# A change to a kernel

A Trainium2 kernel in raw Bass. Each change is traced through the code before it is run; then its result is given, and at the end why.

## The inputs

From the reference program:

~~~python
kernel_name = 'mk_recurrent_d1_jaxref_r8_8d5eb6'
~~~

The reference program's inputs, by name, type and shape:

~~~text
L0_attn_hidden_states: float32 [2, 1024, 512]
L0_attn_W_in: float32 [2048, 512]
L0_attn_conv_w: float32 [1024, 4]
L0_attn_conv_b: float32 [1024]
L0_attn_W_x: float32 [64, 1024]
L0_attn_W_dt: float32 [1024, 32]
L0_attn_b_dt: float32 [1024]
L0_attn_A_log: float32 [1024, 16]
L0_attn_D: float32 [1024]
L0_attn_W_out: float32 [512, 1024]
L0_ffn_gate_w: float32 [512, 8]
L0_ffn_expert_w: float32 [8, 512, 512]
~~~

## The kernel

This version passes the check below. Parts that the changes do not touch are left out, as marked.

~~~python
from contextlib import ExitStack
import concourse.bass as bass
from concourse import mybir
F32 = mybir.dt.float32
I32 = mybir.dt.int32
ALU = mybir.AluOpType
ACT = mybir.ActivationFunctionType
AX_X = mybir.AxisListType.X
P = 128
BATCH, SEQ, H = 2, 1024, 512
D_IN, N, K, R, E = 1024, 16, 4, 32, 8
TOK = BATCH * SEQ
TC = 512
NCH = TOK // TC
PER_ROW = SEQ // TC
NT = D_IN // P
HK = H // P
TT = TC // P
NG = 4
NQ = N // NG
CH = P // NG
NR = P // CH
UNITS = NR * NQ
# ... lines 24 to 28 left out
QUADS = NQ * TILES
RING = 4
REP = 16 * NR
RT = SEQ // P
SLOTS = 2 * RT + E - 1
ROWS = SLOTS * P
# ... lines 35 to 41 stand in the diff
    return SLOT_STEPS.get(NT * (c % PER_ROW) + t, (None, None))
def early_x(c, t):
# ... lines 44 to 48 left out
def on_pool(m):
    return m % NQ in POOL_QUADS.get(m // NQ % (PER_ROW * NT), ())
def dve_pairs(m):
    return m - pool_pairs(m)
def kept_states(m):
    c, rest = divmod(m, NQ * NT)
    kept = 2 * NQ * NT * ((c + 1) // 2)
    return kept + (2 * rest if c % PER_ROW < PER_ROW - 1 else 0)
def scan_moe(nc, x, wx_in, wg_in, wdt_in, wxp, wring, gate_w, means, a_log, conv_w, conv_b, d_skip,
             token_ids, route_consts, bc_dram, rep_rows, xn_rows, xnT_rows, order, slot_rows, s_rows, out):
    with ExitStack() as ctx:
# ... lines 60 to 63 left out
        def sem(name):
            return ctx.enter_context(nc.semaphore(name))
        xnT = sb("xnT", 2, HK, TC)
        w_out = sb("w_out", NT, H)
        drive = sb("drive", RING, NR, TC)
        rep = sb("rep", 2, NR, 2, TC)
# ... lines 70 to 80 left out
        b_all, c_all = sb("b_all", NQ, TC), sb("c_all", NQ, TC)
# ... lines 82 to 93 left out
        a_neg = sb("a_neg", NT * UNITS)
        cw, cb, dsk = sb("cw", NT * K), sb("cb", NT), sb("dsk", NT)
        ident = sb("ident", P)
# ... lines 97 to 104 left out
        ident_i, stats, mv = spare[0][:, 0:P], spare[1][:, 0:96], spare[1][:, 96:128]
        stats, mv = stats.rearrange("p (k f) -> p k f", f=6), mv.rearrange("p (k f) -> p k f", f=2)
        nv, nl, nr, nt_, m1 = (spare[1][:, 128 + 16 * k:144 + 16 * k] for k in range(5))
        logit, rank, cmp_ = (spare[2][:, 128 * k:128 * (k + 1)].rearrange("p (t e) -> p t e", e=E) for k in range(3))
        first, both, pos = (spare[0][:, 128 * k:128 * (k + 1)].rearrange("p (t e) -> p t e", e=E) for k in (1, 2, 3))
# ... lines 110 to 113 left out
        before, ones, slot_no = consts[:, 0:P], consts[:, P:2 * P], consts[:, 2 * P:2 * P + SLOTS]
        r1, r2, e1, e2, e_no = (spare[3][:, lo:lo + n] for lo, n in ((288, 16), (304, 16), (320, 16), (336, 16), (352, BATCH * SLOTS)))
        logit_T, past = res, res[:, 0:BATCH * SLOTS * E].rearrange("p (b j e) -> p b j e", j=SLOTS, e=E)
        x_in = rep[:, :, :, :, :].rearrange("p a r k t -> p (a r k) t")
        x_w = drive[:, 0:2, :, :].rearrange("p s r t -> p (s r) t")
        later_xnT = xy[:, 1, :, :].rearrange("p (c k) t -> p c k t", k=HK)
        second = [x_slot[:, :], xT_slot[:, :, :].rearrange("p k m -> p (k m)"), y_slot[:, :], res[:, :]]
        sc = ps("sc_ps", NR, TC)
        y_ps, x_ps, dt_ps, f_ps = ps("y_ps", TC), ps("x_ps", TC), ps("dt_ps", TC), ps("f_ps", TC)
        def x_bank(j):
            return (x_ps[:, :], sc[:, 2, :], sc[:, 3, :])[j % 3] if j < NT else x_ps[:, :]
        def padded(j):
            if j >= NT or j % 3 == 0:
                return x_pad[:, :]
            return drive[:, 1 + j % 3, 0:2, :].rearrange("p r t -> p (r t)")[:, 0:TC + K - 1]
        def out_bank(c, i):
            if c < NCH - 1:
                return x_ps[:, :] if i % 2 == 0 else f_ps[:, :]
            return (x_ps[:, :], dt_ps[:, :], f_ps[:, :], sc[:, 0, :])[i]
        def gate_bank(c, t):
            return x_ps if t == NT - 1 and c < NCH - 1 else dt_ps
        def residual(c, i):
            return w_ring[:, 1, i, :] if c < NCH - 1 else b_all[:, i, :]
        def xn_part(c, h):
# ... lines 138 to 143 stand in the diff
        s_wdt = sem("s_wdt")
        s_dtu = sem("s_dtu")
        s_wr = [sem(f"s_wr{s}") for s in range(2)]
# ... lines 147 to 153 stand in the diff
        s_res = [sem(f"s_res{c}") for c in range(NCH)]
        s_out = [sem(f"s_out{i}") for i in range(TT)]
        id_zero, id_ok = sem("id_zero"), sem("id_ok")
        stack_ok = sem("stack_ok")
        a_exp, a_ok = sem("a_exp"), sem("a_ok")
        dve_link, act_link = sem("dve_link"), sem("act_link")
# ... lines 160 to 162 left out
        lgT_mm, lgT_ok, lg_mm = sem("lgT_mm"), sem("lgT_ok"), sem("lg_mm")
        lg_d, lg_e = sem("lg_d"), sem("lg_e")
        pick_ok, pos_mm = sem("pick_ok"), sem("pos_mm")
        slot_ok, prob_ok = sem("slot_ok"), sem("prob_ok")
        tok_zero = sem("tok_zero")
        s_zero, s_xn = sem("s_zero"), sem("s_xn")
        s_scat, s_list = [sem(f"s_scat{b}") for b in range(BATCH)], sem("s_list")
# ... lines 170 to 184 left out
        decay_ok, drive_ok, scan_ok = sem("decay_ok"), sem("drive_ok"), sem("scan_ok")
# ... lines 186 to 192 left out
        x_t = x.rearrange("(n p) h -> n p h", p=P)
# ... lines 194 to 196 left out
        def column(t, q, r):
            return t * UNITS + q * NR + r
        def low_done(eng, m):
            if on_pool(m):
                eng.wait_ge(pool_ok, pool_pairs(m + 1))
# ... lines 202 to 216 stand in the diff
                             (cw[:, :], conv_w), (cb[:, :], conv_b), (dsk[:, :], d_skip),
                             (mean_w[0:SSM, :], means), (tok_ids[:, :], token_ids),
                             (consts[:, :], route_consts)):
                sp.dma_start(dst, src).then_inc(s_const, 16)
            for g in range(1, NCH):
                for i in range(TT):
                    sp.dma_start(x_in[:, g * TT + i, :], x_t[g * TT + i]).then_inc(s_x[g], 16)
# ... lines 224 to 235 left out
            for b in range(BATCH):
                sp.dma_start(order[b].rearrange("(p j) o -> p (j o)", p=P),
                             slot_tok[:, SLOTS * b:SLOTS * (b + 1)]).then_inc(s_zero, 16)
            for k in range(16):
                sp.wait_ge(xn_ok, k + 1)
                sp.dma_start(xn_rows[P * k:P * (k + 1), :], x_in[:, k, :]).then_inc(s_xn, 16)
# ... lines 242 to 244 left out
            def load_order(b):
                sp.wait_ge(s_scat[b], 16 * 2 * RT)
# ... lines 247 to 249 left out
            def load_expert(b, j):
# ... lines 251 to 254 left out
                row = sp.value_load(e_row[0:1, SLOTS * b + j:SLOTS * b + j + 1], min_val=0, max_val=P * (E - 1))
# ... lines 256 to 260 left out
            def spread(k):
                sp.wait_ge(s_dtu, 16 * (k + 1))
                if k >= 2:
                    sp.wait_ge(decay_ok, UNITS * (k - 1))
                    drives_done(sp, NQ * (k - 1))
# ... lines 266 to 272 stand in the diff
            def spread_rows(c, q, k, dst, done):
                rows = bc_dram[c, k:k + N, :].rearrange("(o g q) t -> q o g t", o=1, q=NQ)[q]
                sp.dma_start(dst[:, q, :], rows.broadcast_to([CH, NG, TC])).then_inc(done[q], 16)
            def spread_b(c, q):
                if q == 0:
                    sp.wait_ge(s_bc0, 16 * (c + 1))
                if c:
                    drives_done(sp, NQ * (NT * c - 1) + q + 1)
                spread_rows(c, q, 0, b_all, s_b)
            def spread_c(c, q):
                if c:
                    m = NQ * (NT * c - 1) + q
# ... lines 285 to 296 left out
            def load_residual(c):
                rows = x[TC * c:TC * (c + 1), :].rearrange("(i p) h -> p i h", p=P)
                if c == NCH - 1:
                    drives_done(sp, QUADS)
                    sp.dma_start(b_all[:, :, :], rows).then_inc(s_res[c], 16)
# ... lines 302 to 304 left out
                sp.dma_start(w_ring[:, 1, :, :], rows).then_inc(s_res[c], 16)
# ... lines 306 to 313 left out
            for n in range(TILES):
# ... lines 315 to 317 left out
                if n == 3:
                    for half in range(2):
                        sp.dma_start(w_out[:, HK * half:HK * (half + 1), :], wring[E + half]).then_inc(s_wo, 16)
# ... lines 321 to 371 left out
        def _(pool):
            pool.memset(ident_i[:, :], 0.0).then_inc(id_zero, 1)
            pool.wait_ge(id_zero, 1)
            pool.affine_select(out=ident[:, :], in_=ident_i[:, :], compare_op=ALU.not_equal, fill=1.0, base=0,
                               pattern=[[-1, P]], channel_multiplier=1).then_inc(id_ok, 1)
            pool.memset(slot_tok[:, :], 0).then_inc(tok_zero, 1)
            def put_in_order(b, lo, hi):
                for k in range(RT * b + lo, RT * b + hi):
                    for row in (row1, row2):
# ... lines 381 to 388 stand in the diff
            def gather_slot(b, j):
                if j is None:
# ... lines 391 to 400 left out
            def gather_pairs(c, lo, hi):
                b = c // PER_ROW
                if lo == 0:
# ... lines 404 to 406 left out
                for i in range(lo, hi):
# ... lines 408 to 413 left out
            def drives(m):
# ... lines 415 to 424 left out
                pool.tensor_tensor(drive[:, m % RING, :, :], rep[:, n % 2, :, 1, :],
                                   b_all[:, q:q + 1, :].broadcast_to([P, NR, TC]), ALU.mult).then_inc(drive_ok, 1)
            def low_products(m):
# ... lines 428 to 431 left out
                pool.wait_ge(scan_ok, NR * m + 2)
# ... lines 433 to 436 left out
                pool.tensor_tensor(drive[:, m % RING, 0:2, :], drive[:, m % RING, 0:2, :],
                                   c_all[:, q:q + 1, :].broadcast_to([P, 2, TC]), ALU.mult).then_inc(pool_ok, 1)
# ... lines 439 to 445 left out
            for n in range(TILES):
# ... lines 447 to 450 left out
                added = c - 1 if (c and even and t == 1) or (not even and t == NT - 1) else None
                drives(NQ * n + 2)
# ... lines 453 to 468 stand in the diff
                put_in_order(*puts_at(n, 2))
                if added is not None:
# ... lines 471 to 473 left out
                drives(NQ * n + 5)
                low_products(NQ * n + 3)
# ... lines 476 to 485 left out
                add_residual(NCH - 1, i)
        @block.scalar
# ... lines 488 to 494 stand in the diff
                ins.then_inc(act_link, 1)
                act.wait_ge(act_link, links[0])
            def copy_transposed(tiles):
                for k in tiles:
                    act.wait_ge(tr_mm, k + 1)
                    c, j = divmod(k, TT)
                    to = xnT[:, c, :, :] if c < 2 else later_xnT[:, c - 2, :, :]
                    act.copy(to[:, :, P * j:P * (j + 1)],
                             sc[:, k % 2, :].rearrange("p (k t) -> p k t", k=HK)).then_inc(tr_ev, 1)
            def copy_x(j):
                c, t = divmod(j, NT)
                kept = j - 2 if j < NT else j
                if kept > 0:
                    act.wait_ge(conv_ok, kept)
                    act.wait_ge(halo_ok, kept)
                pad = halo[:, t, :] if c % PER_ROW else no_halo[:, :]
                act.activation(padded(j)[:, 0:K - 1], pad, ACT.Copy).then_inc(pad_ok, 1)
                act.wait_ge(x_mm, j + 1)
                act.copy(padded(j)[:, K - 1:], x_bank(j)).then_inc(x_ev, 1)
                act.wait_ge(pad_ok, j + 1)
                act.wait_ge(x_ev, j + 1)
                act.activation(x_bank(j), padded(j)[:, 0:TC], ACT.Identity, scale=cw[:, t * K:t * K + 1],
                               bias=cb[:, t:t + 1]).then_inc(tap_ok, 1)
                act.activation(halo[:, t, :], padded(j)[:, TC:TC + K - 1], ACT.Copy).then_inc(halo_ok, 1)
            def silu_x(j):
                c, t = divmod(j, NT)
                act.wait_ge(conv_ok, j + 1)
                act.activation(xy[:, c % 2, t, :], xy[:, c % 2, t, :], ACT.Silu).then_inc(x_ok, 1)
# ... lines 523 to 544 stand in the diff
                if k:
                    act.wait_ge(dt_ok, k)
                act.activation(t_e[:, :], dt_ps[:, :], ACT.Abs).then_inc(abs_ok, 1)
                act.wait_ge(abs_ok, k + 1)
                act.activation(t_e[:, :], t_e[:, :], ACT.Exp, scale=-1.0).then_inc(exp_ok, 1)
# ... lines 550 to 552 left out
            def keep_dt(k):
# ... lines 554 to 556 left out
                act.copy(dt, dt_ps[:, :]).then_inc(dt_cp, 1)
            def keep_states(m, h):
                n, q = divmod(m, NQ)
# ... lines 560 to 562 left out
                lo = column(t, q, 2 * h)
                if h == 0 and on_pool(m):
                    last = drive[:, m % RING, 0:2, TC - 1]
                else:
                    last = sc[:, 2 * h:2 * h + 2, TC - 1]
                act.activation(state[:, lo:lo + 2], last, ACT.Copy).then_inc(state_ok, 1)
            def decays(m, h):
                n, q = divmod(m, NQ)
                if n >= TILES:
                    return
                t = n % NT
                if m:
                    if h:
                        act.wait_ge(high_ok, m)
                    elif on_pool(m - 1):
                        act.wait_ge(scan_ok, NR * (m - 1) + 2)
                    else:
                        act.wait_ge(low_ok, dve_pairs(m))
# ... lines 581 to 588 stand in the diff
                                   scale=a_neg[:, lo:lo + 1]).then_inc(decay_ok, 1)
            def copy_slot_T(b, j):
# ... lines 591 to 598 left out
                act.copy(xT_slot[:, :, :], f_ps[:, :].rearrange("p (k t) -> p k t", k=HK)).then_inc(xt_ev, 1)
            def copy_slot_y(b, j):
# ... lines 601 to 608 left out
                act.copy(y_slot[:, :], f_ps[:, :]).then_inc(f_ev, 1)
# ... lines 610 to 615 left out
            def copy_out(c, i):
# ... lines 617 to 619 left out
                act.copy(moe[:, i, :], x_ps[:, :]).then_inc(s_ev, 1)
# ... lines 621 to 630 left out
            def diagonal(n):
                if n:
                    act.wait_ge(skip_mm, n)
                act.activation(diag[:, :], ident[:, :], ACT.Copy, scale=dsk[:, n % NT:n % NT + 1]).then_inc(diag_ok, 1)
# ... lines 635 to 647 left out
            def silu_moe(c, lo, hi):
                act.wait_ge(comb_ok, TT * c + hi)
                act.activation(moe[:, lo:hi, :], moe[:, lo:hi, :], ACT.Silu).then_inc(moe_ok, hi - lo)
# ... lines 651 to 655 left out
            def rms_root(c):
                act.wait_ge(mean_mm, c + 1)
                link(act.activation(t_w[0:SSM, :], x_ps[0:SSM, :], ACT.Ln, bias=eps[0:SSM, 0:1]))
                act.activation(t_w[0:SSM, :], t_w[0:SSM, :], ACT.Exp, scale=-0.5).then_inc(ssm_r, 1)
# ... lines 660 to 673 stand in the diff
                b, even = c // PER_ROW, c % PER_ROW == 0
                first_slot, second_slot = slots_at(c, t)
                left_slot = slots_at((n - 1) // NT, (n - 1) % NT)[1] if n else None
# ... lines 677 to 683 stand in the diff
                    keep_dt(n + 1)
                copy_slot_y(b, left_slot)
# ... lines 686 to 693 left out
                decays(m + 1, 0)
                if early is not None:
                    copy_x(NT * (c + 1) + early)
                decays(m + 1, 1)
# ... lines 698 to 702 left out
                decays(m + 2, 0)
# ... lines 704 to 730 left out
                elif n + 2 < TILES:
                    softplus(n + 2)
                decays(m + 4, 0)
# ... lines 734 to 738 left out
        def _(dve):
            links = [0]
            def link(ins):
                links[0] += 1
                ins.then_inc(dve_link, 1)
                dve.wait_ge(dve_link, links[0])
            def newton(v, r, t):
                link(dve.tensor_tensor(t, v, r, ALU.mult))
                link(dve.tensor_tensor(t, t, r, ALU.mult))
                link(dve.tensor_scalar(t, t, -0.5, 1.5, ALU.mult, ALU.add))
                link(dve.tensor_tensor(r, r, t, ALU.mult))
            dve.memset(dt_in[:, :], 1.0).then_inc(dve_link, 1)
# ... lines 751 to 764 stand in the diff
                dve.wait_ge(dve_link, links[0])
                dve.tensor_scalar(nv[:, lo:hi], mv[:, lo:hi, 1], LN_EPS, None, ALU.add).then_inc(ln_v, 1)
            def normalise(tiles):
                for k in tiles:
                    dve.tensor_scalar(x_in[:, k, :], x_in[:, k, :], mv[:, k, 0:1], nr[:, k:k + 1],
                                      ALU.subtract, ALU.mult).then_inc(xn_ok, 1)
# ... lines 771 to 791 stand in the diff
                    if e:
                        dve.tensor_tensor(cmp_[:, :, 0:e], logit[:, :, e:e + 1].broadcast_to([P, 16, e]),
                                          logit[:, :, 0:e], ALU.is_gt).then_inc(dve_link, 1)
                        links[0] += 1
                    dve.tensor_tensor(cmp_[:, :, e:E], logit[:, :, e:e + 1].broadcast_to([P, 16, E - e]),
                                      logit[:, :, e:E], ALU.is_ge).then_inc(dve_link, 1)
                    links[0] += 1
                    dve.wait_ge(dve_link, links[0])
                    link(dve.tensor_tensor(rank[:, :, :], rank[:, :, :], cmp_[:, :, :], ALU.add))
                if hi < E:
                    return
                link(dve.tensor_tensor(logit[:, :, :], logit[:, :, :],
                                       m1.rearrange("p (t o) -> p t o", o=1).broadcast_to([P, 16, E]),
                                       ALU.subtract))
                dve.sem_inc(lg_d, 1)
                link(dve.tensor_scalar(first[:, :, :], rank[:, :, :], 1.0, None, ALU.is_le))
                link(dve.tensor_scalar(both[:, :, :], rank[:, :, :], 2.0, None, ALU.is_le))
# ... lines 809 to 816 stand in the diff
                    link(dve.tensor_tensor(ah[:, :, j, :], ah[:, :, j - 1, :], in_tile[:, :, j - 1, :], ALU.add))
                link(dve.tensor_tensor(count[:, :, :], ah[:, :, RT - 1, :], in_tile[:, :, RT - 1, :], ALU.add))
                link(dve.tensor_scalar(tiles[:, :, :], count[:, :, :], 0.0, None, ALU.is_gt))
                for j in range(1, RT):
# ... lines 821 to 823 left out
                for e in range(1, E):
                    link(dve.tensor_tensor(tile0[:, :, e], tile0[:, :, e - 1], tiles[:, :, e - 1], ALU.add))
                link(dve.tensor_tensor(tile1[:, :, :], tile0[:, :, :], tiles[:, :, :], ALU.add))
                link(dve.tensor_tensor(pos[:, :, :], ahead[:, :, :], earlier, ALU.add))
                for b in range(BATCH):
                    link(dve.scalar_tensor_tensor(out=pos[:, RT * b:RT * (b + 1), :],
                                                  in0=tile0[:, b:b + 1, :].broadcast_to([P, RT, E]), scalar=float(P),
                                                  in1=pos[:, RT * b:RT * (b + 1), :], op0=ALU.mult, op1=ALU.add))
                link(dve.tensor_tensor(both[:, :, :], both[:, :, :], first[:, :, :], ALU.subtract))
                for pick, r, row in ((first, r1, row1), (both, r2, row2)):
                    link(dve.tensor_tensor(sel[:, :, :], pick[:, :, :], pos[:, :, :], ALU.mult))
                    link(dve.tensor_reduce(r, sel[:, :, :], AX_X, ALU.add))
                    link(dve.tensor_copy(row[:, :], r))
                for b in range(BATCH):
                    link(dve.tensor_tensor(past[:, b, :, :], tile1[:, b:b + 1, :].broadcast_to([P, SLOTS, E]),
# ... lines 839 to 843 left out
                dve.sem_inc(slot_ok, 1)
            def route_weights():
                dve.wait_ge(lg_e, 1)
                for pick, e_sum in ((first, e1), (both, e2)):
                    link(dve.tensor_tensor(sel[:, :, :], pick[:, :, :], logit[:, :, :], ALU.mult))
                    link(dve.tensor_reduce(e_sum, sel[:, :, :], AX_X, ALU.add))
                link(dve.tensor_tensor(r1, e1, e2, ALU.add))
                link(dve.reciprocal(r1, r1))
                link(dve.tensor_tensor(p1[:, :], e1, r1, ALU.mult))
                dve.tensor_tensor(p2[:, :], e2, r1, ALU.mult).then_inc(prob_ok, 1)
            def convolve(j):
                c, t = divmod(j, NT)
                dve.wait_ge(tap_ok, j + 1)
                if c == 1:
                    dve.wait_ge(s_stage, 16 * (NCH - 2))
                    dve.wait_ge(lgT_mm, 1)
                if c >= 2:
                    dve.wait_ge(o_mm, TT * (c - 1))
                for k in range(1, K):
                    tap = dve.scalar_tensor_tensor(out=x_bank(j) if k < K - 1 else xy[:, c % 2, t, :], in0=padded(j)[:, k:k + TC],
                                                   scalar=cw[:, t * K + k:t * K + k + 1], in1=x_bank(j),
                                                   op0=ALU.mult, op1=ALU.add)
                    if k < K - 1:
# ... lines 867 to 880 stand in the diff
                dve.wait_ge(ln_ok, k + 1)
                link(dve.scalar_tensor_tensor(out=dt_ps[:, :], in0=dt_ps[:, :], scalar=0.0, in1=t_e[:, :],
                                              op0=ALU.max, op1=ALU.add))
                link(dve.scalar_tensor_tensor(out=dt_ps[:, :], in0=t_w[:, :], scalar=-1.0, in1=dt_ps[:, :],
                                              op0=ALU.add, op1=ALU.subtract))
                dve.tensor_tensor(dt_ps[:, :], t_l[:, :], dt_ps[:, :], ALU.subtract).then_inc(sp_ok, 1)
                dve.wait_ge(sp_ok, k + 1)
                dve.wait_ge(x_ok, k + 1)
                if k:
                    dve.wait_ge(s_dtu, 16 * k)
                dve.tensor_tensor(u, dt_ps[:, :], xy[:, c % 2, t, :], ALU.mult).then_inc(dt_ok, 1)
# ... lines 892 to 898 stand in the diff
                    dve.wait_ge(state_ok, kept_states(m - NQ * NT) + h + 1)
                for r in (2 * h, 2 * h + 1):
                    lo = column(t, q, r)
                    to = drive[:, m % RING, r, :] if h == 0 and on_pool(m) else sc[:, r, :]
                    dve.wait_ge(decay_ok, NR * m + r + 1)
                    dve.tensor_tensor_scan(to, sc[:, r, :], drive[:, m % RING, r, :],
                                           state[:, lo:lo + 1] if follows else 0.0,
                                           ALU.mult, ALU.add).then_inc(scan_ok, 1)
            def products(m, h):
                n, q = divmod(m, NQ)
                c, t = divmod(n, NT)
                dve.wait_ge(scan_ok, NR * m + 2 * h + 2)
                if t == 0:
                    dve.wait_ge(s_c[q], 16 * (c + 1))
                dve.tensor_tensor(drive[:, m % RING, 2 * h:2 * h + 2, :], sc[:, 2 * h:2 * h + 2, :],
                                  c_all[:, q:q + 1, :].broadcast_to([P, 2, TC]),
                                  ALU.mult).then_inc(high_ok if h else low_ok, 1)
            def low(m):
                scans(m, 0)
                if not on_pool(m):
                    products(m, 0)
            def high(m):
                scans(m, 1)
                products(m, 1)
            def gate_tile(n):
                c, t = divmod(n, NT)
                dve.wait_ge(sum_ok, NQ * (n + 1))
                dve.wait_ge(g_ok, n + 1)
                dve.tensor_tensor(xy[:, c % 2, t, :], y_ps[:, :], gate[:, :], ALU.mult).then_inc(gated, 1)
            def combine(c):
                for i in range(TT):
                    k = TT * c + i
                    dve.wait_ge(scaled, k + 1)
                    dve.scalar_tensor_tensor(out=moe[:, i, :], in0=second[i], scalar=p2[:, k:k + 1], in1=moe[:, i, :],
                                             op0=ALU.mult, op1=ALU.add).then_inc(comb_ok, 1)
            def out_tile(c, i):
# ... lines 935 to 940 left out
                dve.tensor_tensor(moe[:, i, :], s_part, moe[:, i, :], ALU.mult).then_inc(o_mul, 1)
            def rms(c):
                dve.wait_ge(ssm_r, c + 1)
                r, mean, tmp = t_w[0:SSM, :], x_ps[0:SSM, :], t_l[0:SSM, :]
                link(dve.scalar_tensor_tensor(out=mean, in0=mean, scalar=RMS_EPS, in1=r, op0=ALU.add, op1=ALU.mult))
                link(dve.tensor_tensor(mean, mean, r, ALU.mult))
                link(dve.scalar_tensor_tensor(out=tmp, in0=mean, scalar=-3.0, in1=r, op0=ALU.add, op1=ALU.mult))
                if c:
                    dve.wait_ge(s_bc0, 16 * c)
# ... lines 950 to 966 stand in the diff
                early, late = early_x(c, t), late_x(c, t)
                chunk_end = t == NT - 1 and c < NCH - 1
# ... lines 969 to 978 stand in the diff
                    step_sizes(n + 1)
                low(m + 1)
                if early is not None:
                    convolve(NT * (c + 1) + early)
                if after_odd and t == 2:
                    out_tile(c - 1, 3)
                high(m + 1)
                low(m + 2)
                if after_odd and t == 1:
                    out_tile(c - 1, 0)
                high(m + 2)
                if late is not None:
                    convolve(NT * (c + 1) + late)
# ... lines 992 to 996 left out
                low(m + 3)
# ... lines 998 to 1014 left out
        def _(pe):
            pe.wait_ge(id_ok, 1)
            def transposes(tiles):
                for k in tiles:
                    pe.wait_ge(xn_ok, k + 1)
                    if k >= 2:
                        pe.wait_ge(tr_ev, k - 1)
                    for h in range(HK):
                        last = pe.transpose(sc[:, k % 2, P * h:P * (h + 1)], x_in[:, k, P * h:P * (h + 1)],
                                            ident[:, :])
                    last.then_inc(tr_mm, 1)
            def router_logits():
                for h in range(HK):
                    for c in range(NCH):
                        last = pe.matmul(f_ps[CH * c:CH * (c + 1), :], w_gate[:, h, :],
                                         xn_part(c, h), start=(h == 0), stop=(h == HK - 1))
                last.then_inc(lgT_mm, 1)
# ... lines 1032 to 1043 stand in the diff
                c, t = divmod(j, NT)
                for h in range(HK):
                    last = pe.matmul(x_bank(j), w(h), xnT[:, c % 2, h, :],
                                     start=(h == 0), stop=(h == HK - 1))
                last.then_inc(x_mm, 1)
            def next_x(j):
# ... lines 1050 to 1052 left out
                if t == 0:
# ... lines 1054 to 1058 left out
                    elif c >= 2:
                        pe.wait_ge(o_mul, TT * (c - 1))
                project_x(j, lambda h: w_x[:, h, :])
            def add_ssm(c, t):
                pe.wait_ge(x_ok, NT * c + t + 1)
                mm = pe.matmul(dt_ps[0:SSM, :], w_ssm[:, t, :], xy[:, c % 2, t, :], start=(t == 0), stop=(t == NT - 1))
                if t == NT - 1:
                    mm.then_inc(ssm_mm, 1)
            def means_of(c):
                pe.wait_ge(sq_ok, c + 1)
                pe.wait_ge(x_ok, NT * (c + 1))
                pe.matmul(x_ps[0:SSM, :], mean_w[0:SSM, :], t_e[0:SSM, :], start=True, stop=True).then_inc(mean_mm, 1)
            def step_sizes(k):
                c, t = divmod(k, NT)
                if t == 0:
                    pe.wait_ge(dtin_ok, c + 1)
                if k:
                    pe.wait_ge(dt_ok, k)
                    pe.wait_ge(dt_cp, k)
                if k >= 2:
                    pe.wait_ge(g_ok, k - 1)
                pe.wait_ge(s_wdt, 16)
                pe.matmul(dt_ps[:, :], w_dt[:, t, :], dt_in[:, :], start=True, stop=True).then_inc(dt_mm, 1)
# ... lines 1082 to 1095 left out
            def turn_slot(b, j):
# ... lines 1097 to 1104 left out
                for h in range(HK):
                    last = pe.transpose(f_ps[:, P * h:P * (h + 1)], x_slot[:, P * h:P * (h + 1)], ident[:, :])
                last.then_inc(xt_mm, 1)
            def expert(b, j):
# ... lines 1109 to 1114 left out
                for h in range(HK):
                    last = pe.matmul(f_ps[:, :], xT_slot[:, h, :], w_ring[:, j % 2, h, :],
                                     start=(h == 0), stop=(h == HK - 1))
                last.then_inc(f_mm, 1)
            def skip(n):
# ... lines 1120 to 1123 left out
                pe.matmul(y_ps[:, :], diag[:, :], xy[:, c % 2, t, :], start=True, stop=False).then_inc(skip_mm, 1)
            def sums(m):
                low_done(pe, m)
                pe.wait_ge(high_ok, m + 1)
                for r in range(NR):
                    last = pe.matmul(y_ps[CH * r:CH * (r + 1), :], stack[:, :], drive[:, m % RING, r, :],
                                     start=False, stop=(m % NQ == NQ - 1))
                last.then_inc(sum_ok, 1)
            def out_tile(c, i, lo=0, hi=NT):
# ... lines 1133 to 1135 left out
                pe.wait_ge(gated, NT * c + hi)
# ... lines 1137 to 1148 left out
                elif lo == 0:
                    if i == 0:
                        pe.wait_ge(s_ev, TT * (b + 1))
                    elif i == 1:
                        pe.wait_ge(g_ok, TILES)
                    elif i == 2:
# ... lines 1155 to 1158 left out
                for t in range(lo, hi):
                    last = pe.matmul(bank, xy[:, c % 2, t, P * i:P * (i + 1)], w_out[:, t, :],
                                     start=(t == 0), stop=(t == NT - 1))
                if hi == NT:
                    last.then_inc(o_mm, 1)
            transposes(range(TT))
            pe.wait_ge(s_const, 16 * 9)
            pe.wait_ge(s_xw, 16)
            pe.wait_ge(tr_ev, TT)
            for t in range(NT):
# ... lines 1169 to 1187 stand in the diff
                m = NQ * n
                b, even = c // PER_ROW, c % PER_ROW == 0
# ... lines 1190 to 1193 left out
                if chunk_end:
                    step_sizes(n + 1)
# ... lines 1196 to 1253 left out
    for lo, count in ((0, R), (R, N), (R + N, N)):
# ... lines 1255 to 1293 left out
~~~

## The check

Each version is built for the chip and then run in the instruction-level simulator with its race detector on. The run must end, and the outputs must be finite and agree with the reference within bounds. A version can fail by a data race, a semaphore race, a deadlock, NaN or inf, wrong values, a read of memory that it has not written, or a refusal by the build. The simulator fills memory that was never written with NaN and refuses most reads of bytes that still belong to an earlier tile.

## Change 1, to the kernel above

~~~diff
--- before.py
+++ after.py
@@ -35,7 +35,6 @@
 POOL_QUADS = {k: (0, 1, 2) if 1 < k < 14 else () for k in range(16)}
 SLOT_STEPS = {2: (None, 0), 3: (1, 2), 4: (3, 4), 5: (5, 6), 6: (7, 8), 7: (9, 10),
               8: (11, 12), 9: (13, 14), 10: (15, 16), 11: (17, 18), 12: (19, 20), 13: (21, 22)}
-TURNS = {2: range(4, 6), 3: range(6, 8), 4: range(8, 10), 5: range(10, 12), 6: range(12, 14), 7: range(14, 16)}
 EARLY_X = {3: 1, 4: 3, 5: 5, 6: 7}
 LATE_X = {2: 0, 3: 2, 4: 4, 5: 6}
 def slots_at(c, t):
@@ -138,6 +137,7 @@
             return xnT[:, c, h, :] if c < 2 else later_xnT[:, c - 2, h, :]
         first_ok = sem("first_ok")
         s_const = sem("s_const")
+        s_x0 = [sem(f"s_x0_{i}") for i in range(TT)]
         s_x = [sem(f"s_x{g}") for g in range(NCH)]
         s_xw = sem("s_xw")
         s_wx, s_wg = sem("s_wx"), sem("s_wg")
@@ -147,7 +147,7 @@
         s_bc0 = sem("s_bc0")
         s_b = [sem(f"s_b{q}") for q in range(NQ)]
         s_c = [sem(f"s_c{q}") for q in range(NQ)]
-        s_rep = [sem(f"s_rep{a}") for a in range(2)]
+        s_rep = [[sem(f"s_rep{a}_{h}") for h in range(2)] for a in range(2)]
         s_wo = sem("s_wo")
         s_stage, s_xnT = sem("s_stage"), sem("s_xnT")
         s_ev, s_keep, s_s = sem("s_ev"), sem("s_keep"), sem("s_s")
@@ -202,15 +202,16 @@
             else:
                 eng.wait_ge(low_ok, dve_pairs(m + 1))
         def drives_done(eng, count):
-            eng.wait_ge(first_ok, 1)
+            eng.wait_ge(first_ok, 2)
             if count > 1:
                 eng.wait_ge(drive_ok, count - 1)
         def rep_landed(eng, k):
-            eng.wait_ge(s_rep[k % 2], REP * (k // 2 + 1))
+            for h in range(2):
+                eng.wait_ge(s_rep[k % 2][h], REP // 2 * (k // 2 + 1))
         @block.sync
         def _(sp):
             for i in range(TT // 2):
-                sp.dma_start(x_in[:, i, :], x_t[i]).then_inc(s_x[0], 16)
+                sp.dma_start(x_in[:, i, :], x_t[i]).then_inc(s_x0[i], 16)
             sp.dma_start(x_w[:, :, :].rearrange("p t (k m) -> p t k m", k=HK),
                          wx_in.rearrange("t p k m -> p t k m")).then_inc(s_xw, 16)
             for dst, src in ((a_neg[:, :], a_log), (w_ssm[:, :, :], wxp), (w_gate[:, :, :], gate_w),
@@ -266,7 +267,7 @@
                 for r in range(NR):
                     rows = rep_rows[k % 2, CH * r:CH * (r + 1), :].rearrange("c (o f) -> c o f", o=1)
                     sp.dma_start(rep[:, k % 2, r, :, :].rearrange("p k t -> p (k t)"),
-                                 rows.broadcast_to([CH, NG, 2 * TC])).then_inc(s_rep[k % 2], 16)
+                                 rows.broadcast_to([CH, NG, 2 * TC])).then_inc(s_rep[k % 2][r // 2], 16)
             def store_rows(c):
                 sp.wait_ge(dtin_ok, c + 1)
                 sp.dma_start(bc_dram[c], dt_in[R:R + 2 * N, :]).then_inc(s_bc0, 16)
@@ -381,8 +382,10 @@
                         pool.indirect_dma_start(order[b][:, :], bass.IndirectOffsetOnAxis(ap=row[:, k:k + 1], axis=0),
                                                 tok_ids[:, k:k + 1], None).then_inc(s_scat[b], 16)
             def puts_at(n, q):
-                if n < 2:
-                    return 0, NQ * n + q, NQ * n + q + 1
+                if n == 0:
+                    return 0, (0, 0, 1, 3)[q], (0, 1, 3, 4)[q]
+                if n == 1:
+                    return 0, NQ + q, NQ + q + 1
                 if n < 6 and q in (0, 2):
                     return 1, 2 * (n - 2) + q // 2, 2 * (n - 2) + q // 2 + 1
                 return 0, 0, 0
@@ -453,16 +456,16 @@
                 low_products(NQ * n)
                 if after_odd or after_even:
                     gather_pairs(c - 1, 0, 2)
-                if n == 0:
-                    pool.wait_ge(slot_ok, 1)
-                    pool.wait_ge(s_const, 16 * 9)
-                    pool.wait_ge(s_zero, 16 * BATCH)
                 put_in_order(*puts_at(n, 0))
                 gather_slot(b, second_slot)
                 drives(NQ * n + 3)
                 low_products(NQ * n + 1)
                 if after_odd or after_even:
                     gather_pairs(c - 1, 2, TT)
+                if n == 0:
+                    pool.wait_ge(slot_ok, 1)
+                    pool.wait_ge(s_const, 16 * 9)
+                    pool.wait_ge(s_zero, 16 * BATCH)
                 put_in_order(*puts_at(n, 1))
                 drives(NQ * n + 4)
                 low_products(NQ * n + 2)
@@ -488,7 +491,7 @@
         def _(act):
             links = [0]
             for i in range(TT // 2, TT):
-                act.dma_start(x_in[:, i, :], x_t[i]).then_inc(s_x[0], 16)
+                act.dma_start(x_in[:, i, :], x_t[i]).then_inc(s_x0[i], 16)
             act.preload_act_table_set(LNEXP)
             def link(ins):
                 links[0] += 1
@@ -523,22 +526,23 @@
             act.wait_ge(ln_v, 1)
             link(act.activation(nl[:, 0:TT], nv[:, 0:TT], ACT.Ln))
             act.activation(nr[:, 0:TT], nl[:, 0:TT], ACT.Exp, scale=-0.5).then_inc(ln_r, 1)
+            copy_transposed(range(TT))
             act.wait_ge(s_const, 16 * 9)
             act.activation(a_neg[:, :], a_neg[:, :], ACT.Exp).then_inc(a_exp, 1)
-            copy_transposed(range(TT))
-            copy_x(0)
-            copy_x(1)
+            for t in range(3):
+                copy_x(t)
             act.wait_ge(ln_v, 2)
             link(act.activation(nl[:, TT:], nv[:, TT:], ACT.Ln))
             act.activation(nr[:, TT:], nl[:, TT:], ACT.Exp, scale=-0.5).then_inc(ln_r, 1)
             act.preload_act_table_set(SILU)
             silu_x(0)
-            for t in range(2, NT):
+            silu_x(1)
+            for t in range(3, NT):
                 copy_x(t)
-                copy_transposed(TURNS[t])
+                if t == NT - 1:
+                    copy_transposed(range(TT, 6))
                 silu_x(t - 1)
-            act.wait_ge(lgT_mm, 1)
-            act.copy(logit_T[:, :], f_ps[:, :]).then_inc(lgT_ok, 1)
+            copy_transposed(range(6, 10))
             silu_x(NT - 1)
             def softplus(k):
                 act.wait_ge(dt_mm, k + 1)
@@ -581,8 +585,8 @@
                     keep_states(m - 1, h)
                     if (m - 1) // (NQ * NT) % PER_ROW < PER_ROW - 1:
                         act.wait_ge(state_ok, kept_states(m - 1) + h + 1)
-                if q == 0 and h == 0:
-                    rep_landed(act, n)
+                if q == 0:
+                    act.wait_ge(s_rep[n % 2][h], REP // 2 * (n // 2 + 1))
                 for r in (2 * h, 2 * h + 1):
                     lo = column(t, q, r)
                     act.activation(sc[:, r, :], rep[:, n % 2, r, 0, :], ACT.Exp,
@@ -660,14 +664,18 @@
             rms(0)
             act.preload_act_table_set(LNEXP)
             rms_root(0)
+            copy_transposed(range(10, 16))
             softplus(0)
             keep_dt(0)
+            act.wait_ge(lgT_mm, 1)
+            act.copy(logit_T[:, :], f_ps[:, :]).then_inc(lgT_ok, 1)
             keep_rows(0)
-            act.wait_ge(lg_d, 1)
-            act.activation(logit[:, :, :], logit[:, :, :], ACT.Exp).then_inc(lg_e, 1)
             softplus(1)
             act.wait_ge(a_ok, 1)
             decays(0, 0)
+            decays(0, 1)
+            act.wait_ge(lg_d, 1)
+            act.activation(logit[:, :, :], logit[:, :, :], ACT.Exp).then_inc(lg_e, 1)
             for n in range(TILES):
                 c, t = divmod(n, NT)
                 m = NQ * n
@@ -677,7 +685,8 @@
                 early, late, left = early_x(c, t), late_x(c, t), late_x(c, t - 1)
                 chunk_end = t == NT - 1 and c < NCH - 1
                 rms_tile = t == NT - 2 and c < NCH - 1
-                decays(m, 1)
+                if n:
+                    decays(m, 1)
                 if chunk_end:
                     softplus(n + 1)
                 elif t < NT - 1:
@@ -751,14 +760,16 @@
             dve.memset(no_halo[:, :], 0.0).then_inc(dve_link, 1)
             dve.memset(eps[:, :], RMS_EPS).then_inc(dve_link, 1)
             links[0] += 3
-            def variances(chunks):
-                for g in chunks:
+            def spreads(g):
+                if g:
                     dve.wait_ge(s_x[g], 16 * TT)
-                    for k in range(g * TT, (g + 1) * TT):
-                        dve.bn_stats(stats[:, k, :], x_in[:, k, :]).then_inc(dve_link, 1)
-                        links[0] += 1
+                for k in range(g * TT, (g + 1) * TT):
+                    if g == 0:
+                        dve.wait_ge(s_x0[k], 16)
+                    dve.bn_stats(stats[:, k, :], x_in[:, k, :]).then_inc(dve_link, 1)
+                    links[0] += 1
+            def variances(lo, hi):
                 dve.wait_ge(dve_link, links[0])
-                lo, hi = chunks[0] * TT, (chunks[-1] + 1) * TT
                 for k in range(lo, hi):
                     dve.bn_aggr(mv[:, k, :], stats[:, k, :]).then_inc(dve_link, 1)
                     links[0] += 1
@@ -771,21 +782,19 @@
             def roots(count, lo, hi):
                 dve.wait_ge(ln_r, count)
                 newton(nv[:, lo:hi], nr[:, lo:hi], nt_[:, lo:hi])
-            variances([0])
+            spreads(0)
+            variances(0, TT)
             roots(1, 0, TT)
             normalise(range(TT))
             dve.wait_ge(id_ok, 1)
             link(dve.tensor_reduce(stack[:, :], ident[:, :].rearrange("p (c g) -> p c g", g=NG), AX_X, ALU.add))
             dve.sem_inc(stack_ok, 1)
-            dve.wait_ge(a_exp, 1)
-            dve.tensor_scalar(a_neg[:, :], a_neg[:, :], -1.0, None, ALU.mult).then_inc(a_ok, 1)
-            variances(list(range(1, NCH)))
             per_chunk, per_row = "p (c j) e -> p c j e", "p (b j) e -> p b j e"
             def route_ranks(lo, hi):
                 if lo == 0:
                     dve.wait_ge(lg_mm, 1)
                     link(dve.tensor_copy(logit[:, :, :].rearrange(per_chunk, j=TT),
-                                         sc[:, 3, :].rearrange("p (j c f) -> p c j f", c=NCH, f=CH)[:, :, :, 0:E]))
+                                         y_ps[:, :].rearrange("p (j c f) -> p c j f", c=NCH, f=CH)[:, :, :, 0:E]))
                     link(dve.tensor_reduce(m1, logit[:, :, :], AX_X, ALU.max))
                     link(dve.memset(rank[:, :, :], 0.0))
                 for e in range(lo, hi):
@@ -809,8 +818,8 @@
                 dve.sem_inc(pick_ok, 1)
             def route_rows():
                 dve.wait_ge(pos_mm, 1)
-                earlier = y_ps[:, 0:128].rearrange("p (t e) -> p t e", e=E)
-                in_tile = y_ps[:, 128:256].rearrange("p (b j e) -> p b j e", j=RT, e=E)
+                earlier = f_ps[:, 0:128].rearrange("p (t e) -> p t e", e=E)
+                in_tile = f_ps[:, 128:256].rearrange("p (b j e) -> p b j e", j=RT, e=E)
                 ah = ahead[:, :, :].rearrange(per_row, j=RT)
                 link(dve.memset(ahead[:, :, :], 0.0))
                 for j in range(1, RT):
@@ -867,14 +876,23 @@
                         link(tap)
                     else:
                         tap.then_inc(conv_ok, 1)
+            spreads(1)
+            dve.wait_ge(a_exp, 1)
+            dve.tensor_scalar(a_neg[:, :], a_neg[:, :], -1.0, None, ALU.mult).then_inc(a_ok, 1)
+            spreads(2)
+            convolve(0)
+            spreads(3)
+            variances(TT, NCH * TT)
+            convolve(1)
+            roots(2, TT, NCH * TT)
             dve.wait_ge(dve_link, links[0])
-            convolve(0)
-            roots(2, TT, NCH * TT)
-            normalise(TURNS[2])
-            convolve(1)
-            for t in range(2, NT):
-                if t + 1 in TURNS:
-                    normalise(TURNS[t + 1])
+            convolve(2)
+            normalise(range(TT, 2 * TT))
+            convolve(3)
+            normalise(range(2 * TT, 3 * TT))
+            convolve(4)
+            normalise(range(3 * TT, 4 * TT))
+            for t in range(5, NT):
                 convolve(t)
             def step_sizes(k):
                 c, t = divmod(k, NT)
@@ -892,7 +910,9 @@
             def scans(m, h):
                 n, q = divmod(m, NQ)
                 c, t = divmod(n, NT)
-                if h == 0:
+                if m == 0:
+                    dve.wait_ge(first_ok, h + 1)
+                elif h == 0:
                     drives_done(dve, m + 1)
                 follows = c % PER_ROW > 0
                 if follows:
@@ -950,17 +970,20 @@
                     dve.wait_ge(dt_mm, NT * c)
                 dve.scalar_tensor_tensor(out=dt_in[0:SSM, :], in0=tmp, scalar=-0.5, in1=dt_ps[0:SSM, :],
                                          op0=ALU.mult, op1=ALU.mult).then_inc(dtin_ok, 1)
-            route_ranks(0, E // 2)
             rms(0)
-            route_ranks(E // 2, E)
             step_sizes(0)
-            route_rows()
-            route_weights()
-            rep_landed(dve, 0)
+            route_ranks(0, E)
             dve.wait_ge(s_b[0], 16)
             dve.wait_ge(conv_ok, NT)
-            dve.tensor_tensor(drive[:, 0, :, :], rep[:, 0, :, 1, :],
-                              b_all[:, 0:1, :].broadcast_to([P, NR, TC]), ALU.mult).then_inc(first_ok, 1)
+            for h in range(2):
+                dve.wait_ge(s_rep[0][h], REP // 2)
+                dve.tensor_tensor(drive[:, 0, 2 * h:2 * h + 2, :], rep[:, 0, 2 * h:2 * h + 2, 1, :],
+                                  b_all[:, 0:1, :].broadcast_to([P, 2, TC]), ALU.mult).then_inc(first_ok, 1)
+                scans(0, h)
+                products(0, h)
+                if h == 0:
+                    route_rows()
+            route_weights()
             for n in range(TILES):
                 c, t = divmod(n, NT)
                 m = NQ * n
@@ -969,10 +992,11 @@
                 rms_tile = t == NT - 2 and c < NCH - 1
                 even = c % PER_ROW == 0
                 after_odd, after_even = c and even, not even
-                low(m)
-                if n == 0:
+                if n:
+                    low(m)
+                    high(m)
+                else:
                     step_sizes(1)
-                high(m)
                 if n:
                     gate_tile(n - 1)
                 if chunk_end:
@@ -1032,12 +1056,12 @@
             def turn_logits():
                 pe.wait_ge(lgT_ok, 1)
                 for j in range(TT):
-                    last = pe.transpose(sc[:, 3, P * j:P * (j + 1)], logit_T[:, P * j:P * (j + 1)], ident[:, :])
+                    last = pe.transpose(y_ps[:, P * j:P * (j + 1)], logit_T[:, P * j:P * (j + 1)], ident[:, :])
                 last.then_inc(lg_mm, 1)
             def count_pairs():
                 pe.wait_ge(pick_ok, 1)
                 for k, m in enumerate((before, ones)):
-                    last = pe.matmul(y_ps[:, P * k:P * (k + 1)], m, both[:, :, :].rearrange("p t e -> p (t e)"),
+                    last = pe.matmul(f_ps[:, P * k:P * (k + 1)], m, both[:, :, :].rearrange("p t e -> p (t e)"),
                                      start=True, stop=True)
                 last.then_inc(pos_mm, 1)
             def project_x(j, w):
@@ -1169,19 +1193,22 @@
                 if t >= 3:
                     pe.wait_ge(conv_ok, t - 2)
                 project_x(t, lambda h: x_w[:, t, P * h:P * (h + 1)])
-                if t >= 2:
-                    transposes(TURNS[t])
-                    add_ssm(0, t - 2)
+                if t >= 4:
+                    add_ssm(0, t - 4)
+            for t in range(NT - 4, NT - 2):
+                add_ssm(0, t)
+            transposes(range(TT, 6))
             add_ssm(0, NT - 2)
+            transposes(range(6, 10))
+            add_ssm(0, NT - 1)
+            means_of(0)
+            transposes(range(10, 16))
+            step_sizes(0)
             pe.wait_ge(tr_ev, NCH * TT)
             router_logits()
-            add_ssm(0, NT - 1)
             turn_logits()
-            means_of(0)
-            step_sizes(0)
+            step_sizes(1)
             count_pairs()
-            step_sizes(1)
-            pe.wait_ge(slot_ok, 1)
             pe.wait_ge(stack_ok, 1)
             for n in range(TILES):
                 c, t = divmod(n, NT)
~~~

### Trace

1. Inventory, in diff order.
- TURNS goes.
- Semaphores `s_x0[0..3]` replace `s_x[0]`; `s_rep` splits into `[a][h]`.
- `drives_done` waits `first_ok` 2; `rep_landed` waits both halves.
- SP and ACT input loads increment `s_x0[i]`; spread increments `s_rep[k % 2][r // 2]`.
- `puts_at` and the pool's `slot_ok` wait shift by one place.
- ACT: the prologue order of `copy_x`, `copy_transposed`, `silu_x` and the `logit_T` copy; `decays(0, 1)` is hoisted.
- DVE: `spreads`/`variances` split; logits read from `y_ps`, counts from `f_ps`; first drive in halves; `scans(0, h)` and `products(0, h)` hoisted around `route_rows`.
- PE: transposes regrouped, router logits after `step_sizes(0)`, `turn_logits` into `y_ps`, `count_pairs` into `f_ps`, the `slot_ok` wait removed.

2. Input loads. Each `s_x0[k]` gets one DMA of 16, and `spreads(0)` waits 16 on each k before `bn_stats`. Groups 1 to 3 still wait `s_x[g]` at 64. No printed line waits `s_x[0]` any more. The DMA page's danger of several DMAs on one count does not apply to a one-DMA semaphore.

3. `s_rep` counts. REP = 64 and each half gets two DMAs, 32 = `REP // 2`. For k = 0 the wait is 32, for k = 2 it is 64. Could spread(2) meet a wait meant for spread(0)? It first waits `decay_ok` 16 and `drives_done(sp, 4)`, hence `first_ok` 2 and `drive_ok` 3. DVE's two waits on `s_rep[0][h]` precede `first_ok` 2, and ACT's precede the decays. Ordered. In `decays` the q = 0 wait for half h covers rows 2h, 2h+1; later q reuse the same rep half.

4. DVE statistics. `spreads(1)`, `(2)`, `(3)` increment `dve_link` and raise `links[0]` by 4 each; `variances` waits that total before `bn_aggr`. The a_neg multiply waits `a_exp` 1, issued by ACT after `copy_transposed(range(4))`, which needs only tiles normalised earlier. `roots(2, ...)` waits `ln_r` 2; ACT reaches it after `copy_x(0..2)`, whose `kept = j - 2` is at most 0, so no convolution is needed. `ln_v` 2 comes from `variances`, after `convolve(0)`, which needs `tap_ok` 1 only. No cycle.

5. PE/ACT prologue, run by hand. PE projects 0, 1, 2; t = 3 waits `conv_ok` 1, t = 4 waits 2 then `add_ssm(0, 0)` (`x_ok` 1), up to t = 7: `conv_ok` 5, `x_ok` 4. ACT by then has done `silu_x(0..5)` and waits `tr_mm` 5 at t = 7 after `copy_x(7)`. PE runs `add_ssm` 4 and 5 (`x_ok` 5, 6: available) and transposes 4, 5. ACT does `silu_x(6)`; PE `add_ssm` 6 takes `x_ok` 7, then transposes 6 to 9 with `tr_ev` 5 to 8 from `copy_transposed(range(6, 10))`. Then `silu_x(7)` gives `x_ok` 8 for `add_ssm` 7 and `means_of`.

6. Transposes 10 to 15: k = 12 needs `tr_ev` 11, from ACT after `rms_root(0)`, which needs `mean_mm` 1 issued before them. Closed. `step_sizes(0)` takes `dtin_ok` from `rms(0)`, now free of `route_ranks`. Tiles 4 to 15 of `x_in` alias rep: spread(0) waits `s_dtu` 16, hence `dt_ok`, hence `step_sizes(0)`, behind every transpose on an engine whose matmuls complete in program order. That overwrite is ordered.

7. Aliases of the convolution. `x_bank` for j = 2, 5 is `sc[:, 3]` and j = 1, 4, 7 is `sc[:, 2]`. `decays(0, 1)` writes both. `silu_x(7)` waited `conv_ok` 8 on the same ACT queue, and the logits no longer sit in `sc[:, 3]`. Banks 0 and 1 were last written by transposes that ACT itself drained. The first drive overwrites `x_w` only after `conv_ok` 8. `copy_x(3)` reuses `x_pad` after `conv_ok` 1.

8. Routing chain. PE `router_logits` raises `lgT_mm`; ACT, past `keep_dt(0)`, copies `f_ps` and raises `lgT_ok`; `turn_logits` fills `y_ps`, `lg_mm`. `step_sizes(1)` needs `dt_ok` 1 and `dt_cp` 1, both given by step 0. `count_pairs` waits `pick_ok`. DVE `route_ranks(0, E)` depends only on `lg_mm`, so `pick_ok` arrives. `later_xnT` in `xy[:, 1]` stays live for the later router; `convolve` for c = 1 still waits `lgT_mm`.

9. Removed PE `slot_ok` wait. It used to protect `y_ps` from `skip(0)`. The DVE copy out of `y_ps` is linked before `pick_ok`, and `count_pairs` waits `pick_ok` earlier on the PE queue. Now `f_ps` needs protection while `route_rows` reads it. `count_pairs` overwrites it after `lgT_ok`, so ACT has read the logits. The next writer is `turn_slot` for slot 0 (step 2, from `SLOT_STEPS`). Its data depends on the scatters, which follow the pool's `slot_ok`. The exact wait of `turn_slot` is left out, but the gathered order cannot exist sooner. Two `start=True` matmuls in `f_ps` use disjoint columns, and the PSUM page says `first_mm` clears bits, not data.

10. First quad. DVE: half 0, `first_ok` 1, `scans(0, 0)` waits `first_ok` 1 and `decay_ok` 1, 2. ACT issues `decays(0, 0)` after `softplus(1)`, which needs PE `step_sizes(1)`, ahead of `count_pairs`. `products(0, 0)` raises `low_ok` to 1 = `dve_pairs(1)`, as `on_pool(0)` is false. `route_rows` then waits `pos_mm`, with PE free to deliver. Half 1 waits `decay_ok` 3, 4 from the hoisted `decays(0, 1)`, which waits only `s_rep[0][1]`. ACT's `lg_d` wait is behind both decays and DVE raised it in `route_ranks`; `route_weights` gets `lg_e`. `high_ok` 1 comes once, since the loop skips low/high at n = 0.

11. Does anything needed by `products(0, 0)` wait for routing? It needs `s_c[0]` 16 and `s_b[0]` 16. The printed head of `spread_c` waits only under `if c`; the rest is left out, as is SP's prologue order. No printed line makes either depend on `slot_ok`.

12. Pool. `puts_at(0, q)` gives none, 0..1, 1..3, 3..4; n = 1 gives 4 to 7: eight rows, each twice, 256 = `16 * 2 * RT`. `slot_ok`, `s_const` and `s_zero` are waited before the first non-empty put. `drives(3)` ahead of it needs ring slot 3, whose pad use ended before `first_ok`. The waits inside `drives` and the home of `spare` are left out.

13. Activation tables: the logit Exp and softplus run after `preload_act_table_set(LNEXP)`, both Silus before it. Nothing there changes operand legality.

14. Weighing. No printed line yields a cycle, an unguarded overwrite or a wrong count. The riskiest new access is `route_rows` reading `f_ps` with the PE no longer held at `slot_ok`; the pool's `slot_ok` wait before the scatters that feed slot 0 closes it. Residual doubt lies in unseen aliases of the routing scratch. A pass is forecast.

Verdict before the run: it passes the check (chance of passing: 75 in 100).

### Result

The version passed the check.

## Why change 1 passed

A near version failed with a data race:

~~~text
PsumBankConflict: PSUM bank conflict (core 0): Activation WRITE(sc_ps) and the earlier DVE READ(sc_ps) both use PSUM bank 3, partitions 0-31, and nothing orders them: the earlier instruction is DVE instruction #96 and engine Activation is only synchronized with DVE instructions through #95.
Prior Instruction I-5147 : DVE TensorCopy wait:S[lg_mm]>=1 out=[dt.float32@moe_set+1024:[[2048, 128], [1, 128]]] in=[dt.float32@sc_ps_set+1536:[[2048, 128], [32, 4], [128, 4], [1, 8]]]  update:S[dve_link]++1
[cut]
~~~

From that version to this one (the hunks that bear on the fault; 5 others are left out):

~~~diff
--- before.py
+++ after.py
@@ -796,5 +795,5 @@
                     dve.wait_ge(lg_mm, 1)
                     link(dve.tensor_copy(logit[:, :, :].rearrange(per_chunk, j=TT),
-                                         sc[:, 3, :].rearrange("p (j c f) -> p c j f", c=NCH, f=CH)[:, :, :, 0:E]))
+                                         y_ps[:, :].rearrange("p (j c f) -> p c j f", c=NCH, f=CH)[:, :, :, 0:E]))
                     link(dve.tensor_reduce(m1, logit[:, :, :], AX_X, ALU.max))
                     link(dve.memset(rank[:, :, :], 0.0))
@@ -1056,5 +1057,5 @@
                 pe.wait_ge(lgT_ok, 1)
                 for j in range(TT):
-                    last = pe.transpose(sc[:, 3, P * j:P * (j + 1)], logit_T[:, P * j:P * (j + 1)], ident[:, :])
+                    last = pe.transpose(y_ps[:, P * j:P * (j + 1)], logit_T[:, P * j:P * (j + 1)], ident[:, :])
                 last.then_inc(lg_mm, 1)
             def count_pairs():
~~~

The hoisted `decays(0, 1)` on ACT was the place most likely to break. It writes `sc[:, 2]` and `sc[:, 3]`, waiting only for `s_rep[0][1]`, and now stands before `act.wait_ge(lg_d, 1)`. The kernel before the change issued both decays after that wait, and DVE raises `lg_d` after the linked copy of the logits. That ordered ACT after the DVE read.

Two lines keep the new order right. `pe.transpose(y_ps[:, P * j:P * (j + 1)], ...)` writes the logits, and `route_ranks` reads `y_ps[:, :]`. No decay touches that bank. `skip(0)` reuses `y_ps` only after `count_pairs` waits `pick_ok`, which follows the linked copy.

The near version kept the logits in `sc[:, 3, :]`. Its message names I-5147, the DVE TensorCopy waiting `lg_mm`, reading `sc_ps_set+1536`, which is 3 × 512 and so bank 3. ACT was synchronized with DVE through #95, one short of #96. The writer's id is cut; it is likely the r = 3 activation of `decays(0, 1)`. The PE write was ordered, since `softplus(1)` needs `step_sizes(1)`, issued after `turn_logits`.

The message supplies the rule: two engines on one PSUM bank and the same partitions must be ordered. The PSUM page agrees.

The trace in hindsight. The forecast was right. Step 7 decided it: "the logits no longer sit in `sc[:, 3]`" closes the near version's fault. Step 14 ranked the `f_ps` read as riskiest; the near run shows the bank 3 overlap was the live danger.

Step 13 is false: "both Silus before it". Eight prologue Silus, `silu_x(0)` to `silu_x(7)`, precede `rms_root(0)`.

Step 5 misplaces two counts: `tr_ev` 5 and 6 come from `copy_transposed(range(TT, 6))`, and only 7 and 8 of those it lists come from `copy_transposed(range(6, 10))`. The order it concludes still holds.

Step 6 is incomplete: `x_in` views all 16 tiles of `rep`, and `spread(0)` writes tiles 0 to 7. The `dt_ok` link to `s_dtu` is in left-out lines.

Steps 9, 11 and 12 also rested on left-out lines: the waits of `turn_slot`, SP's prologue order, and the waits in `drives`. The pass settles those doubts for the simulator only; on a chip, not run.

To carry over. When an instruction that writes a PSUM bank is hoisted above a wait, list every other engine's access to that bank and the same 32-partition quadrants which the wait used to order, and check that each has moved to another bank or quadrant or is ordered in another way.
